# A change to a kernel

A Trainium2 kernel in raw Bass for eight cores. Each change is traced through the code before it is run; then its result is given, and at the end why.

## The inputs

From the reference program:

~~~python
kernel_name = 'mk_conv_preact_d2_conv_nchw128_c6f1c3'
~~~

The reference program's inputs, by name, type and shape, before any split over the cores:

~~~text
x: float32 [104, 128, 16, 16]
L0_conv_w_in: float32 [384, 128]
L0_conv_b_in: float32 [384]
L0_conv_w_out: float32 [128, 128]
L0_conv_b_out: float32 [128]
L1_conv_w_down: float32 [128, 128, 9]
L1_conv_w_up: float32 [128, 128, 9]
L1_conv_w_right: float32 [128, 128, 9]
L1_conv_w_left: float32 [128, 128, 9]
~~~

## The kernel

This version passes the check below. Parts that the changes do not touch are left out, as marked.

~~~python
from contextlib import ExitStack
import numpy as np
import concourse.bass as bass
from concourse import mybir
F32 = mybir.dt.float32
F32R = mybir.dt.float32r
ACT = mybir.ActivationFunctionType
ALU = mybir.AluOpType
AX = mybir.AxisListType
IMAGES, C, SIDE = 104, 128, 16
L = SIDE * SIDE
T = 26
B = IMAGES // T
CORES = 8
HEADS = 4
DH = C // HEADS
# ... lines 17 to 19 left out
STEPS = SIDE - 1
# ... lines 21 to 23 left out
PAIRS = TAPS // 2
QT = L // 128
UNITS = HEADS * QT
PARTS = 3 * DH
ROWS = PARTS + 2
# ... lines 29 to 35 stand in the diff
        angles += [(45 * j, -90 + 45 * i) for j in range(8)]
    angles = np.array(angles)
    d = np.abs(angles.reshape(T, 1, 2) - angles.reshape(1, T, 2))
    d = np.sum(np.minimum(d, 360 - d), axis=2)
    near = d == 45
# ... lines 41 to 50 left out
NEAR = neighbours()
ORDER = [25, 18, 19, 0, 10, 20, 11, 21, 12, 3, 13, 4, 2]
OWN = len(ORDER)
assert sorted(ORDER + [opposite(m) for m in ORDER]) == list(range(T))
for _m in range(T):
    assert sorted(opposite(n) for n in NEAR[_m]) == sorted(NEAR[opposite(_m)])
PREP = []
for _m in ORDER:
    PREP += [n for n in [_m] + NEAR[_m] if n not in PREP]
N = len(PREP)
QUERY = [PREP.index(m) for m in ORDER]
KEYS = [[PREP.index(n) for n in NEAR[m]] for m in ORDER]
assert all(len(n) in (3, 4) for n in KEYS)
NEEDS = [max(KEYS[p] + [QUERY[p]]) for p in range(OWN)]
# ... lines 65 to 104 stand in the diff
Y_TABLES = [slice(0, FULL), slice(FULL, OWN)]
Y_STAGE_SLOTS = (97, 99, 101)
FIRST_PAIRS_SLOT = 92
FIRST_ROWS = 4
# ... lines 109 to 125 stand in the diff
def sum_groups(p):
    tiles = range(2 * len(KEYS[p]))
    if p < OWN - 2:
        return [(tiles[0:4], POOL), (tiles[4:], POOL)]
    if p == OWN - 2:
# ... lines 131 to 154 left out
def live(p):
    return 0 <= p < OWN
def scored_at(s):
# ... lines 158 to 160 left out
    last = 2 * len(KEYS[p]) - 1
# ... lines 162 to 167 left out
def values_at(s):
    last = 2 * len(KEYS[OWN - 1]) - 1
# ... lines 170 to 173 left out
def at_least(engine, semaphore, count):
    if count > 0:
        engine.wait_ge(semaphore, count)
def build(nc, x, small, w_sweep, out):
# ... lines 178 to 180 left out
    with ctx:
        def sem(name):
            return ctx.enter_context(nc.semaphore(name))
        def sb(stack, name, shape, dt=F32):
            return stack.enter_context(nc.sbuf_tensor(name, shape, dt))
        cst = sb(ctx, "cst", [128, SMALL])
        minus_unit = sb(ctx, "minus_unit", [128, 128])
        ones = sb(ctx, "ones", [128, DH])
        out_bias = sb(ctx, "out_bias", [128, 1])
        x_all = sb(ctx, "x_all", [128, N, L])
        y_all = sb(ctx, "y_all", [128, OWN, L])
        w_first = sb(ctx, "w_first", [128, TAPS * C])
        stats = sb(ctx, "stats", [128, N, 6])
        stats_y = sb(ctx, "stats_y", [128, OWN, 6])
        work = sb(ctx, "work", [128, 7, N])
        norm = sb(ctx, "norm", [128, 2, N])
        norm_y = sb(ctx, "norm_y", [128, 2, OWN])
        warm = sb(ctx, "warm", [128, 512])
        table_in = sb(ctx, "table_in", [128, 2])
        parts = sb(attention, "parts", [128, PARTS_RING, 4, L], F32R)
        kstack = sb(attention, "kstack", [128, PLACES, HEADS, L], F32R)
        v = sb(attention, "v", [128, PLACES, QT * C])
        probs = sb(attention, "probs", [128, P_RING, HEADS * L])
        sums = sb(attention, "sums", [128, S_RING, HEADS * L])
        qstack = sb(attention, "qstack", [128, Q_RING, HEADS, L], F32R)
# ... lines 206 to 208 left out
        max_rows = sb(attention, "max_rows", [2 * UNITS, 2, 128], F32R)
# ... lines 210 to 216 left out
        before = sb(ctx, "before", [128, 2, 2, HALF * OWN])
# ... lines 218 to 221 left out
        ps_t = [ctx.enter_context(nc.psum_tensor(f"ps_t{i}", [128, 512], F32)) for i in range(2)]
        ps_m = [ctx.enter_context(nc.psum_tensor(f"ps_m{i}", [128, 512], F32)) for i in range(M_RING)]
        ps_o = [ctx.enter_context(nc.psum_tensor(f"ps_o{i}", [128, 512], F32)) for i in range(2)]
        ps_k = ctx.enter_context(nc.psum_tensor("ps_k", [128, 512], F32))
        ps_max = ps_k[0:2 * UNITS, 0:128]
        s_small = [sem(f"constants_loaded{i}") for i in range(2)]
        s_x = [sem(f"x_loaded{i}") for i in range(N)]
# ... lines 229 to 234 left out
        s_link = sem("dve_step")
        s_mean = sem("channel_means_made")
        s_var = sem("channel_variances_made")
        s_veps = sem("group_variance_plus_eps_made")
        s_ob = sem("value_bias_projected")
        s_ob2 = sem("output_bias_made")
        s_avg = sem("group_average_made")
# ... lines 242 to 247 stand in the diff
        s_vp = sem("v_projected")
        s_v = sem("v_copied")
        s_wr = [sem(f"k_parts_written{i}") for i in range(N)]
        s_wq = [sem(f"q_parts_written{i}") for i in range(N)]
        s_ks = [sem(f"keys_stacked{i}") for i in range(N)]
        s_qs = [sem(f"query_stacked{i}") for i in range(Q_RING)]
# ... lines 254 to 258 left out
        s_mc = sem("max_rows_copied")
        s_mk = [sem(f"max_stacked{i}") for i in range(2)]
# ... lines 261 to 282 left out
        s_sum = sem("evens_and_odds_added")
        s_kept = sem("even_positions_kept")
        s_pre = sem("last_column_prepared")
        s_oc = sem("output_column_made")
        s_out = sem("out_stored")
# ... lines 288 to 319 stand in the diff
            return (ps_m + ps_t)[(m - LAST_SCORES) % (M_RING + 2)], m - M_RING - 1 if m >= LAST_SCORES + M_RING else 0
        def last_in(bank_of, bank, j):
            return max([i + 1 for i in range(j) if bank_of(i) is bank], default=0)
        def line(d, at):
            return state[:, at, :, :] if d < 2 else state[:, :, at, :]
# ... lines 325 to 347 left out
        def add_tiles(engine, adder, s):
# ... lines 349 to 352 left out
            if begins:
                at_least(engine, s_d, products)
                first = probs[:, (tile - 1) % P_RING, :]
            else:
                engine.wait_ge(s_add[adder], before)
                first = sums[:, place, :]
            engine.tensor_tensor(sums[:, place, :], first, probs[:, tile % P_RING, :], ALU.add).then_inc(s_add[adder], 1)
        @block.sync
        def _(sp):
            sp.dma_start(x_all[:, 0, :], x[:, 0, :]).then_inc(s_x[0], 16)
            sp.dma_start(x_all[:, 1, :], x[:, 1, :]).then_inc(s_x[1], 16)
            sp.dma_start(x_all[:, 2, :], x[:, 2, :]).then_inc(s_x[2], 16)
            sp.dma_start(x_all[:, 3, :], x[:, 3, :]).then_inc(s_x[3], 16)
            sp.dma_start(cst[:, AVG:SMALL], small[:, AVG:SMALL]).then_inc(s_small[0], 16)
# ... lines 367 to 381 stand in the diff
                            sp.wait_ge(s_t, 2 * units_until(p - Q_RING))
                        for row, first, stop in ((0, 2, 3), (1, 2, 4)):
                            sp.dma_start(stack_rows(qstack, p % Q_RING, row, stop - first),
                                         stacked(QUERY[p], first, stop)).then_inc(s_qs[p % Q_RING], 16)
                for j in range(N):
                    if s != STACK_SLOT[j]:
                        continue
                    sp.wait_ge(s_wr[j], 16)
                    if BEFORE[j] is not None:
                        sp.wait_ge(s_t, 2 * units_until(LAST_USE[BEFORE[j]]))
                    for row, first, stop in ((0, 0, 2), (2, 0, 1)):
# ... lines 393 to 404 stand in the diff
            sp.dma_start(w_later[:, :, :], w_sweep[:, 1:4, :]).then_inc(s_w2, 16)
            for k, (lo, hi) in enumerate(OUT_GROUPS):
                if lo == 0:
                    sp.wait_ge(s_even, number(4 * STEPS))
                    sp.wait_ge(s_odd, 4 * STEPS)
                else:
                    sp.wait_ge(s_oc, 2 * (SIDE - lo))
                sp.dma_start(out[:, lo:hi, :], out_cols[:, lo:hi, :, :].rearrange("c w h i -> c w (h i)")
                             ).then_inc(s_out, 16)
            sp.wait_ge(s_out, 16 * len(OUT_GROUPS))
        @block.gpsimd
        def _(pool):
            pool.memset(ones[:, :], 1.0).then_inc(s_ones, 1)
            for k in range(PLACES):
                pool.wait_ge(s_ones, k + 1)
                pool.memset(kstack[PARTS:ROWS, k, :, :].bitcast(F32), 1.0).then_inc(s_ones, 1)
            pool.wait_ge(s_ones, PLACES + 1)
            def add_pairs(d, first, stop):
                w = taps(d).rearrange("c (k o) -> c k o", o=C)
                nc.gpsimd.tensor_tensor(w_pairs[:, d, first:stop, :], w[:, 2 * first + 1:2 * stop:2, :],
                                        w[:, 2 * first + 2:2 * stop + 1:2, :], ALU.add).then_inc(s_wp, stop - first)
# ... lines 426 to 443 left out
            nc.gpsimd.tensor_tensor(line(3, 0), line(3, 0), y_line(3, 0), ALU.add).then_inc(s_pre, 1)
            for j in range(STEPS):
                at, k = place(3, j), number(3 * STEPS + j)
                pool.wait_ge(s_even, k)
                nc.gpsimd.tensor_tensor(evens(out_cols[:, at, :, :]), by_position(before[:, k % 2, 0, :]),
                                        evens(y_line(3, at)), ALU.add).then_inc(s_oc, 1)
                pool.wait_ge(s_odd, 3 * STEPS + j)
                nc.gpsimd.tensor_tensor(odds(out_cols[:, at, :, :]), odds(line(3, at)),
                                        odds(y_line(3, at)), ALU.add).then_inc(s_oc, 1)
        @block.scalar
        def _(act):
            def square_root(which, images):
                act.wait_ge(s_veps, which + 1)
# ... lines 457 to 469 stand in the diff
                        act.wait_ge(s_t, 2 * n + half + 1)
                        if half == 0 and n >= P_RING:
                            act.wait_ge(s_pv, n - P_RING + 1)
                            user, uses = TILE_FREE[n - P_RING]
                            act.wait_ge(s_d if user == NONE else s_add[user], uses)
                        nc.scalar.activation(probs[:, n % P_RING, 512 * half:512 * half + 512],
                                             score_bank(2 * n + half)[0][:, :], ACT.Exp, scale=SCALE).then_inc(s_e, 1)
                if r == MAX_AT and live(i + 1):
                    p = i + 1
# ... lines 479 to 501 stand in the diff
                    if BEFORE[j] is not None:
                        act.wait_ge(s_pv, units_until(LAST_USE[BEFORE[j]]))
                    nc.scalar.activation(v[:, PLACE[j], :], v_bank(j)[:, 0:QT * C], ACT.Copy).then_inc(s_v, 1)
                if s == 8 * OWN:
                    nc.scalar.activation(table_in[:, 1:2], table_in[:, 0:1], ACT.Sqrt)
            def normalise(i, rows):
                columns = y_all[:, i, :].rearrange("c (h w) -> c h w", w=SIDE)
                nc.scalar.activation(state[:, rows, :, i], columns[:, rows, :], ACT.Identity,
                                     scale=norm_y[:, 0, i:i + 1], bias=norm_y[:, 1, i:i + 1]).then_inc(s_cols, 1)
            square_root(Y_TABLE, Y_TABLES[0])
            parts_stored(act)
            act.wait_ge(s_norm, Y_TABLE + 1)
# ... lines 514 to 516 left out
            act.wait_ge(s_norm, Y_TABLE + 2)
# ... lines 518 to 522 left out
        def _(dve):
            vec = nc.vector
            vec.memset(warm[:, :], 1.0).then_inc(s_warm, 1)
            vec.memset(table_in[:, :], 1.0).then_inc(s_warm, 1)
# ... lines 527 to 532 left out
            def norm_tables(which, stage, images, stat_of, table):
                both, var, veps, root, scratch, t2, r = (work[:, i, images] for i in range(7))
                stat = [stat_of[:, images, k] for k in range(6)]
                scale, bias = table[:, 0, images], table[:, 1, images]
                n = images.stop - images.start
                bank = average_bank(which)
                avg_both, avg_var = bank[:, 0:n], bank[:, 32:32 + n]
                if stage == 0:
                    dve.wait_ge(s_st if which >= Y_TABLE else s_stat, images.stop)
                    vec.tensor_tensor(both, stat[1], stat[4], ALU.add).then_inc(s_mean, 1)
                    vec.tensor_tensor(scratch, stat[2], stat[5], ALU.add)
                    link(vec.tensor_tensor(t2, stat[1], stat[4], ALU.subtract))
                    link(vec.tensor_tensor(t2, t2, t2, ALU.mult))
                    link(vec.scalar_tensor_tensor(var, scratch, 4.0 / L, t2, ALU.mult, ALU.add))
                elif stage == 1:
                    dve.wait_ge(s_avg, 2 * which + 1)
                    link(vec.tensor_tensor(t2, both, avg_both, ALU.subtract))
                    link(vec.tensor_tensor(scratch, t2, t2, ALU.mult))
                    vec.tensor_tensor(var, scratch, var, ALU.add).then_inc(s_var, 1)
                elif stage == 2:
                    dve.wait_ge(s_avg, 2 * which + 2)
                    vec.tensor_scalar(veps, avg_var, 0.25, EPS, ALU.mult, ALU.add).then_inc(s_veps, 1)
                else:
                    dve.wait_ge(s_rt, which + 1)
                    link(vec.reciprocal(r, root))
                    link(vec.scalar_tensor_tensor(scratch, r, -0.5, veps, ALU.mult, ALU.mult))
                    link(vec.tensor_tensor(scratch, scratch, r, ALU.mult))
                    link(vec.scalar_tensor_tensor(scale, scratch, 1.5, r, ALU.add, ALU.mult))
                    vec.scalar_tensor_tensor(bias, avg_both, -0.5, scale, ALU.mult, ALU.mult).then_inc(s_norm, 1)
            def statistics(images):
                for j in images:
                    dve.wait_ge(s_x[x_dma(j)], 16)
                    vec.bn_stats(stats[:, j, :], x_all[:, j, :]).then_inc(s_stat, 1)
            def row_maxima(p, w, half):
                n = len(KEYS[p][2 * half:2 * half + 2])
                m = 2 * (UNITS * p + w) + half
# ... lines 569 to 594 stand in the diff
                if live(q):
                    row_maxima(q, w, 0)
                if live(q):
                    row_maxima(q, w, 1)
                if r == 3 and live(i + 1):
                    p = i + 1
                    dve.wait_ge(s_mr, 2 * UNITS * (p + 1))
                    at_least(dve, s_mt, p - 1)
# ... lines 603 to 608 stand in the diff
                    vec.bn_stats(stats_y[:, p, :], y_all[:, p, :]).then_inc(s_st, 1)
                for half in range(2):
                    p = query_at(s, INVERT_AT[half])
                    if p is not None and not last_query(p):
                        lo = L // 2 * half
# ... lines 614 to 622 left out
                if p is not None and not last_query(p):
                    dve.wait_ge(s_rc, 2 * p + 2)
                    at_least(dve, s_op, p - 1)
                    vec.tensor_tensor(attn[:, p % 2, :], ps_o[p % 2][:, 0:L], recip[:, :], ALU.mult).then_inc(s_n, 1)
                p = query_at(s, Y_AT)
                if p is not None and not last_query(p):
                    dve.wait_ge(s_op, p + 1)
                    dve.wait_ge(s_ob2, 1)
                    vec.scalar_tensor_tensor(y_all[:, p, :], ps_o[p % 2][:, 0:L], out_bias[:, 0:1], x_all[:, QUERY[p], :],
                                             ALU.add, ALU.add).then_inc(s_y, 1)
# ... lines 633 to 662 left out
            for step in range(1, 4 * STEPS + 1):
                d, j = (step - 1) // STEPS, (step - 1) % STEPS + 1
                at, k, last = place(d, j), number(step), step == 4 * STEPS
# ... lines 666 to 686 left out
                vec.tensor_tensor(even_sum[:, :], conv_o[:, 0:HALF * OWN], even_conv[:, :], ALU.add).then_inc(s_es, 1)
# ... lines 688 to 690 left out
                vec.scalar_tensor_tensor(evens(out_cols[:, at, :, :]) if last else by_position(before[:, k % 2, 0, :]),
                                         by_position(even_sum[:, :]), 0.0, evens(line(d, at)),
                                         ALU.max, ALU.add).then_inc(s_even, 1)
                vec.tensor_tensor(odd_rest[:, :], conv_o[:, OWN:(HALF + 1) * OWN], even_conv[:, :], ALU.add).then_inc(s_or, 1)
                dve.wait_ge(s_ps, step)
                dve.wait_ge(s_or, step)
                vec.tensor_tensor(odd_conv[:, :], conv_s, odd_rest[:, :], ALU.subtract).then_inc(s_os, 1)
                dve.wait_ge(s_os, step)
                vec.scalar_tensor_tensor(odds(out_cols[:, at, :, :] if last else line(d, at)), by_position(odd_conv[:, :]), 0.0,
                                         odds(line(d, at)), ALU.max, ALU.add).then_inc(s_odd, 1)
                if not last:
                    dve.wait_ge(s_odd, step)
                    vec.tensor_tensor(by_position(before[:, k % 2, 1, :]), by_position(before[:, k % 2, 0, :]),
                                      odds(line(d, at)), ALU.add).then_inc(s_sum, 1)
        @block.tensor
        def _(pe):
            mm = nc.tensor.matmul
            def group_average(which, k, images):
                n = images.stop - images.start
                pe.wait_ge((s_mean, s_var)[k], which + 1)
                mm(average_bank(which)[:, 32 * k:32 * k + n], cst[:, AVG:AVG + 128], work[:, k, images],
                   start=True, stop=True).then_inc(s_avg, 1)
# ... lines 713 to 720 stand in the diff
                              qstack[0:PARTS, p % Q_RING, h, 128 * qt:128 * qt + 128],
                              kstack[0:PARTS, PLACE[j], h, :], start=True, stop=True)
                last.then_inc(s_ms, 1)
            def scores(p, u, half):
                n = UNIT0[p] + u
                j, kt = KEYS[p][u // 2], u % 2
                bank, emptied = score_bank(2 * n + half)
# ... lines 728 to 730 left out
                for k in range(2):
                    last = mm(bank[:, L * k:L * k + L],
                              kstack[0:ROWS, PLACE[j], 2 * half + k, 128 * kt:128 * kt + 128],
                              qstack[0:ROWS, p % Q_RING, 2 * half + k, :], start=True, stop=True)
                last.then_inc(s_t, 1)
            def max_rows_product(p, s):
                pe.wait_ge(s_mp, 2 * (p + 1))
                pe.wait_ge(s_v, last_in(v_bank, ps_k, sum(at < s for at in VALUE_SLOT)))
# ... lines 739 to 743 left out
                mm(ps_max, max_parts[:, p % 2, 0:2 * UNITS], minus_unit[:, :], start=False, stop=True).then_inc(s_mt, 1)
            def row_sums(products):
                for p, at, adder, added, ends in products:
# ... lines 747 to 751 left out
                    for h in range(HEADS):
                        last = mm(ps_o[p % 2][DH * h:DH * h + DH, L:2 * L], ones[:, :], tile[:, L * h:L * h + L],
                                  start=False, stop=ends, skip_group_check=True)
                    last.then_inc(s_d, 1)
            def keep_warm(times, bank):
                for _ in range(times):
                    mm(bank[:, :], warm[:, 0:128], warm[:, :], start=True, stop=True)
# ... lines 759 to 786 stand in the diff
                    if live(q):
                        row_scores(q, w, half)
                for p, u in scored_at(s)[1:]:
                    scores(p, u, 0)
                    scores(p, u, 1)
                row_sums([product for product in SUM_PRODUCTS.get(s, ()) if product[2] == NONE])
                for p, u in values_at(s):
                    if live(p) and u < 2 * len(KEYS[p]):
# ... lines 795 to 801 stand in the diff
                        pe.wait_ge(s_e, 2 * n + 2)
                        for h in range(HEADS):
                            last = mm(ps_o[p % 2][DH * h:DH * h + DH, 0:L],
                                      v[:, PLACE[j], C * kt + DH * h:C * kt + DH * h + DH],
                                      probs[:, n % P_RING, L * h:L * h + L],
                                      start=(u == 0), stop=(u == 2 * len(KEYS[p]) - 1), skip_group_check=True)
                        last.then_inc(s_pv, 1)
# ... lines 809 to 814 stand in the diff
                if p is not None and not last_query(p):
                    pe.wait_ge(s_n, p + 1)
                    mm(ps_o[p % 2][:, 0:L], cst[:, W_O:W_O + 128], attn[:, p % 2, :],
                       start=True, stop=True).then_inc(s_op, 1)
                if s in VALUE_SLOT:
                    j = VALUE_SLOT[s]
# ... lines 821 to 850 stand in the diff
                pe.wait_ge(s_n, OWN + half)
                mm(ps_t[half][:, 0:L // 2], cst[:, W_O:W_O + 128], attn[:, (OWN - 1) % 2, L // 2 * half:L // 2 * (half + 1)],
                   start=True, stop=True).then_inc(s_op, 1)
            keep_warm(WARM_LAST[1], ps_m[0])
# ... lines 855 to 858 left out
            for step in range(1, 4 * STEPS + 1):
# ... lines 860 to 883 left out
                for i in range(TAPS // 2 + 1):
                    tap_at, shift = (i + 1) % (PAIRS + 1), (i + 1) % (PAIRS + 1) - PAIRS // 2
                    lo, hi = max(0, -shift), HALF - max(0, shift)
                    last = strips(by_position(conv_e)[:, lo:hi, :], tap(2 * tap_at), line_evens[:, lo + shift:hi + shift, :],
# ... lines 888 to 891 left out
                for i in range(PAIRS):
# ... lines 893 to 898 left out
                    last = strips(conv_o[:, lo:hi, :], tap(2 * i + 1), line_odds[:, lo + shift:hi + shift, :],
                                  i == 0, i == PAIRS - 1)
                last.then_inc(s_po, 1)
# ... lines 902 to 904 left out
def core_images(core):
    sample, half = divmod(core, 2)
    return [sample * T + (opposite(m) if half else m) for m in PREP]
def kernel(x, L0_conv_w_in, L0_conv_b_in, L0_conv_w_out, L0_conv_b_out,
# ... lines 909 to 912 left out
    average = np.kron(np.eye(C // GROUP, dtype=np.float32), np.full((GROUP, GROUP), 1.0 / GROUP, np.float32))
    by_channel = np.arange(C).reshape(HEADS, DH).T.reshape(C)
    orders = [by_channel, by_channel, np.arange(C)]
    b_in = np.asarray(L0_conv_b_in).reshape(3, C)
    small = np.concatenate(
# ... lines 918 to 924 stand in the diff
    images = np.asarray(x).reshape(IMAGES, C, L)
    maps = [{"x_dram": np.ascontiguousarray(images[core_images(core)].transpose(1, 0, 2)),
             "small_dram": small, "sweep_dram": sweeps} for core in range(CORES)]
    nc = _bacc.Bacc("TRN2", target_bir_lowering=False, num_devices=CORES)
    args = [nc.dram_tensor(name, a.shape, F32, kind="ExternalInput").ap() for name, a in maps[0].items()]
# ... lines 930 to 933 left out
    for core in range(CORES):
# ... lines 935 to 939 left out
~~~

## The check

Each version is built for the chip and then run in the instruction-level simulator with its race detector on. The run must end, and the outputs must be finite and agree with the reference within bounds. A version can fail by a data race, a semaphore race, a deadlock, NaN or inf, wrong values, a read of memory that it has not written, or a refusal by the build. The simulator fills memory that was never written with NaN and refuses most reads of bytes that still belong to an earlier tile.

## Change 1, to the kernel above

~~~diff
--- before.py
+++ after.py
@@ -29,7 +29,8 @@
 EPS = 1e-5
 W_Q, W_K, W_V, W_O, AVG, IDENT, BIAS = 0, 128, 256, 384, 512, 640, 768
 B_Q, B_K, B_V, B_O = BIAS, BIAS + 1, BIAS + 2, BIAS + 3
-SMALL = BIAS + 4
+STACK_BIAS = BIAS + 4
+SMALL = STACK_BIAS + 2 * HEADS
 def neighbours():
     angles = [(0, 90), (0, -90)]
     for i in range(1, 4):
@@ -65,40 +66,38 @@
 LAST_USE = [max(p for p in range(OWN) if j in KEYS[p]) for j in range(N)]
 UNIT0 = [2 * sum(len(n) for n in KEYS[:p]) for p in range(OWN + 1)]
 AHEAD = 12
-PREP_SLOT = [-43, -42, -41, -40, -36, -34, -32, -30, -5, -4, -3, 5, 13, 21, 29, 37, 45, 53, 61, 69]
-AT = {s: j for j, s in enumerate(PREP_SLOT)}
-FIRST_SLOT, LAST_SLOT = -44, 8 * OWN + 20
+FIRST_SLOT, LAST_SLOT = -12, 8 * OWN + 20
+FIRST_WRITE_SLOT = -40
 URGENT = NEEDS[0] + 1
-EARLY = sum(s < 0 for s in PREP_SLOT)
-LO_SLOT = [s + 3 for s in PREP_SLOT]
-VALUE_SLOT = {s + (5 if j < URGENT else 2 if j < EARLY else 4): j for j, s in enumerate(PREP_SLOT)}
-COPY_SLOT = {s + (6 if j < URGENT else 3 if j < EARLY else 5): j for j, s in enumerate(PREP_SLOT)}
+BY_SLOT = max(KEYS[1]) + 1
+assert 0 not in KEYS[0] and QUERY[0] == 0 and QUERY[1] in KEYS[0] and BY_SLOT == 7
+STACKS = [(QUERY[0], 1)] + [(j, 0) for j in KEYS[0]]
+K_JOB = [j not in KEYS[0] for j in range(N)]
+Q_JOB = [j in QUERY and j != QUERY[0] for j in range(N)]
+JOBS = [j for j in range(N) if K_JOB[j] or Q_JOB[j]]
+assert JOBS[:3] == [0, QUERY[1], URGENT]
+def jobs_until(j):
+    return sum(m <= j for m in JOBS)
+PREP_SLOT = [None] * BY_SLOT + [-12, -10, -5, -4, 5, 13, 21, 29, 37, 45, 53, 61, 69]
+AT = {s: j for j, s in enumerate(PREP_SLOT) if s is not None}
+EARLY = sum(s is None or s < 0 for s in PREP_SLOT)
+LO_AT = {s + 3: j for s, j in AT.items()}
+VALUE_SLOT = {-12: 0, -11: 1, -10: 2, -9: 3, -8: 4, -7: 5, -6: 6, -5: 7, -3: 8, -2: 9, -1: 10}
+VALUE_SLOT.update({s + 4: j for s, j in AT.items() if j >= EARLY})
+COPY_SLOT = {s + 1: j for s, j in VALUE_SLOT.items()}
 assert len(VALUE_SLOT) == len(COPY_SLOT) == N
-K_WRITE_SLOT = [s + 4 for s in PREP_SLOT]
-Q_WRITE_SLOT = [s + 4 for s in PREP_SLOT]
-STACK_SLOT = [s + 9 for s in PREP_SLOT]
-QUERY_SLOT = [max(8 * p - 22, PREP_SLOT[QUERY[p]] + 9) for p in range(OWN)]
-assert 0 not in KEYS[0] and QUERY[0] == 0 and QUERY[1] < URGENT and NEEDS[1] == URGENT + 2
-Q_WRITE_SLOT[0], QUERY_SLOT[0] = -40, -36
-K_WRITE_SLOT[1:URGENT] = range(-39, -40 + URGENT)
-STACK_SLOT[1:URGENT] = range(-35, -36 + URGENT)
-K_WRITE_SLOT[0], Q_WRITE_SLOT[QUERY[1]] = -31, -30
-K_WRITE_SLOT[URGENT:URGENT + 3] = -31, -29, -28
-STACK_SLOT[0], QUERY_SLOT[1] = -29, -28
-STACK_SLOT[URGENT:URGENT + 3] = -27, -26, -25
-Q_WRITE_SLOT[URGENT:URGENT + 4] = -21, -20, -24, -19
-K_WRITE_SLOT[URGENT + 3], STACK_SLOT[URGENT + 3] = -23, -22
-assert all(STACK_SLOT[j] <= 8 * p - AHEAD for p in range(OWN) for j in KEYS[p])
-assert all(QUERY_SLOT[p] <= 8 * p - AHEAD for p in range(OWN))
-TABLES = [slice(0, URGENT), slice(URGENT, 8), slice(8, N)]
-STAGE_SLOTS = [(FIRST_SLOT,) * 4, (-41, -40, -39, -38), (-28, -27, -26, -25)]
-STAGES_AT = {s: [(t, k) for t, slots in enumerate(STAGE_SLOTS) for k in range(4) if slots[k] == s]
-             for slots in STAGE_SLOTS for s in slots}
+K_WRITE_SLOT = [-40, None, None, None, -38, -37, -35, -31, -29, 0, 1] + [s + 4 for s in PREP_SLOT[EARLY:]]
+Q_WRITE_SLOT = [None, None, -39, None, -25, -1, -30, 3, 2, None, 3] + [s + 4 for s in PREP_SLOT[EARLY:]]
+STACK_SLOT = [-37, None, None, None, -34, -33, -32, -28, -1, 3, 6] + [s + 9 for s in PREP_SLOT[EARLY:]]
+QUERY_SLOT = [None, -36, -27, -24] + [max(8 * p - 22, Q_WRITE_SLOT[QUERY[p]] + 5) for p in range(4, OWN)]
+assert all(STACK_SLOT[j] <= 8 * p - AHEAD for p in range(3, OWN) for j in KEYS[p] if K_JOB[j])
+assert all(QUERY_SLOT[p] <= 8 * p - AHEAD for p in range(1, OWN))
+TABLES = [slice(0, URGENT), slice(URGENT, EARLY), slice(EARLY, N)]
+LAST_STAGES = {-5: 0, -4: 1, -3: 2, -1: 3}
+LAST_ROOT_SLOT = -2
 TABLE_OF = [1 + t for j in range(N) for t, images in enumerate(TABLES) if images.start <= j < images.stop]
-assert all(PREP_SLOT[j] > STAGE_SLOTS[TABLE_OF[j] - 1][3] for j in range(N))
-STATISTICS = {FIRST_SLOT: range(URGENT), -42: range(URGENT, 8), -37: range(8, 11), -36: range(11, 14),
-              -35: range(14, 16), -34: range(16, 18), -32: range(18, N)}
-assert sorted(sum((list(r) for r in STATISTICS.values()), [])) == list(range(N))
+STATISTICS = {-12: range(11, 12), -11: range(12, 13), -10: range(13, 14), -9: range(14, 15), -5: range(15, N)}
+assert sorted(sum((list(r) for r in STATISTICS.values()), [])) == list(range(EARLY, N))
 INVERT_AT, DIVIDE_AT, PROJECT_AT, Y_AT, Y_STATISTICS_AT = (11, 12), 13, 14, 15, 16
 UNIT_SLOT = -7
 FULL = OWN - 2
@@ -109,17 +108,18 @@
 PAIRS_FROM = 4
 MAX_AT = 5
 assert all((s - MAX_AT) % 8 == 0 for s in PREP_SLOT[EARLY:])
+ACT_ROWS = 2
 PLACE, BEFORE = [], []
 _busy = []
 for _j in range(N):
-    _free = [k for k, m in enumerate(_busy) if 8 * LAST_USE[m] + 10 < PREP_SLOT[_j]]
+    _free = [k for k, m in enumerate(_busy) if PREP_SLOT[_j] is not None and 8 * LAST_USE[m] + 10 < PREP_SLOT[_j]]
     _k = _free[0] if _free else len(_busy)
     BEFORE.append(_busy[_k] if _free else None)
     _busy[_k:_k + 1] = [_j]
     PLACE.append(_k)
 PLACES = len(_busy)
 P_RING, S_RING, Q_RING, G_RING, PARTS_RING, M_RING = 6, 2, 4, 4, 8, 3
-WARM_UP = (4, (1, 2), (0, 0), (1, 0))
+WARM_UP = (4, (1, 2))
 WARM_LAST = (1, 1, 1, 2)
 LAST_SCORES = 2 * (UNIT0[OWN - 2] + 8 * 2 - AHEAD)
 POOL, VECTOR, NONE = range(3)
@@ -242,6 +242,9 @@
         s_rt = sem("square_root_made")
         s_norm = sem("norm_tables_made")
         s_g = sem("g_made")
+        s_sp = sem("stacked_parts_projected")
+        s_sh = sem("stacked_hi_parts_made")
+        s_sl = sem("stacked_lo_parts_made")
         s_kq = sem("k_and_q_projected")
         s_hi = sem("hi_parts_made")
         s_lo = sem("lo_parts_made")
@@ -288,32 +291,43 @@
         Y_TABLE = len(TABLES)
         block = ctx.enter_context(nc.Block())
         def average_bank(which):
-            return ps_k if which >= Y_TABLE else ps_m[M_RING - 1]
+            return ps_k[:, 0:64] if which >= Y_TABLE else ps_k[:, L:L + 64]
+        def g_of(j):
+            return probs[:, j // HEADS, L * (j % HEADS):L * (j % HEADS) + L] if j < EARLY else g[:, j % G_RING, :]
+        def stack_bank(u):
+            return (ps_t + ps_m)[u % 4]
+        def stack_head(n, h):
+            j, query = STACKS[n]
+            return qstack[0:PARTS, 0, h, :] if query else kstack[0:PARTS, PLACE[j], h, :]
+        def stack_bias(n, h, rows):
+            return cst[rows, STACK_BIAS + HEADS * STACKS[n][1] + h:STACK_BIAS + HEADS * STACKS[n][1] + h + 1]
         def pair_weights(d, i):
             return w_pairs[:, d, i, :]
         def parts_stored(engine):
             for j in range(N - PARTS_RING, N):
                 engine.wait_ge(s_wr[j], 16)
-                if own(j):
+                if Q_JOB[j]:
                     engine.wait_ge(s_wq[j], 16)
         def last_query(p):
             return p == OWN - 1
         def x_dma(j):
             return j if j < 4 else j - j % 4
-        def own(j):
-            return j in QUERY
         def units_until(p):
             return UNIT0[p + 1]
         def kq_bank(j):
-            if j < URGENT:
-                return (ps_t + ps_m[0:2])[j]
-            return ps_o[0] if j == EARLY - 1 else ps_t[j % 2] if j < EARLY else ps_k
+            if j < URGENT or j == EARLY - 1:
+                return ps_o[0]
+            return ps_t[j % 2] if j < EARLY else ps_k
+        def jobs_before(j):
+            return max([jobs_until(m) for m in JOBS if m < j and kq_bank(m) is kq_bank(j)], default=0)
         def v_bank(j):
             return ps_o[1] if j < EARLY and (j % 2 == (j < EARLY - 3)) else ps_k
         def stacked(j, first, stop):
             return parts_dram[j, first:stop].rearrange("k (d h) l -> (k d) (h l)", h=HEADS)
         def stack_rows(stack, at, row, parts):
             return stack[DH * row:DH * (row + parts), at, :, :].bitcast(F32).rearrange("r h l -> r (h l)")
+        def stacked_max(p):
+            return qstack[PARTS:ROWS, p % Q_RING, :, :].bitcast(F32).rearrange("p h (k l) -> p (h k) l", l=128)
         def score_bank(m):
             if m < LAST_SCORES:
                 return ps_t[m % 2], m - 1
@@ -367,15 +381,15 @@
             sp.dma_start(cst[:, 0:AVG], small[:, 0:AVG]).then_inc(s_small[1], 16)
             for j in range(4, N, 4):
                 sp.dma_start(x_all[:, j:j + 4, :], x[:, j:j + 4, :]).then_inc(s_x[j], 16)
-            for s in range(FIRST_SLOT, LAST_SLOT):
+            for s in range(FIRST_WRITE_SLOT, LAST_SLOT):
                 for first, slots, written in ((0, K_WRITE_SLOT, s_wr), (2, Q_WRITE_SLOT, s_wq)):
                     for j in range(N):
-                        if s == slots[j] and (first == 0 or own(j)):
-                            sp.wait_ge(s_lo, j + 1)
+                        if s == slots[j] and (K_JOB, Q_JOB)[first // 2][j]:
+                            sp.wait_ge(s_lo, jobs_until(j))
                             sp.dma_start(parts_dram[j, first:first + 2].rearrange("k c l -> c k l"),
                                          parts[:, j % PARTS_RING, first:first + 2, :].bitcast(F32)
                                          ).then_inc(written[j], 16)
-                for p in range(OWN):
+                for p in range(1, OWN):
                     if s == QUERY_SLOT[p]:
                         sp.wait_ge(s_wq[QUERY[p]], 16)
                         if p >= Q_RING:
@@ -393,12 +407,10 @@
                         sp.dma_start(stack_rows(kstack, PLACE[j], row, stop - first),
                                      stacked(j, first, stop)).then_inc(s_ks[j], 16)
                 i, r = divmod(s, 8)
-                if r == MAX_AT and live(i + 1):
+                if r == MAX_AT and live(i + 1) and i + 1 >= ACT_ROWS:
                     p = i + 1
                     sp.wait_ge(s_mc, p + 1)
-                    sp.dma_start(qstack[PARTS:ROWS, p % Q_RING, :, :].bitcast(F32)
-                                 .rearrange("p h (k l) -> p (h k) l", l=128),
-                                 max_rows[:, p % 2, :].bitcast(F32)).then_inc(s_mk[p % 2], 16)
+                    sp.dma_start(stacked_max(p), max_rows[:, p % 2, :].bitcast(F32)).then_inc(s_mk[p % 2], 16)
                 if s == 8:
                     sp.dma_start(w_first[:, :], w_sweep[:, 0, :]).then_inc(s_w, 16)
             sp.wait_ge(s_st, OWN)
@@ -457,13 +469,55 @@
                 nc.scalar.activation(work[:, 3, images], work[:, 2, images], ACT.Sqrt).then_inc(s_rt, 1)
             act.wait_ge(s_warm, 2)
             nc.scalar.activation(table_in[:, 1:2], table_in[:, 0:1], ACT.Sqrt)
+            def make_g(j):
+                act.wait_ge(s_norm, TABLE_OF[j])
+                if j >= EARLY:
+                    at_least(act, s_vp, j - G_RING + 1 if j - G_RING >= EARLY else 0)
+                nc.scalar.activation(g_of(j), x_all[:, j, :], ACT.Identity,
+                                     scale=norm[:, 0, j:j + 1], bias=norm[:, 1, j:j + 1]).then_inc(s_g, 1)
+            def stacked_hi(u):
+                n, heads = u // 2, range(2 * (u % 2), 2 * (u % 2) + 2)
+                act.wait_ge(s_sp, u + 1)
+                for k, h in enumerate(heads):
+                    last = nc.scalar.activation(stack_head(n, h), stack_bank(u)[0:PARTS, L * k:L * k + L], ACT.Identity,
+                                                bias=stack_bias(n, h, slice(0, PARTS)))
+                last.then_inc(s_sh, 1)
+            def hi_parts(j):
+                act.wait_ge(s_kq, jobs_until(j))
+                if j >= PARTS_RING:
+                    if K_JOB[j - PARTS_RING]:
+                        act.wait_ge(s_wr[j - PARTS_RING], 16)
+                    if Q_JOB[j - PARTS_RING]:
+                        act.wait_ge(s_wq[j - PARTS_RING], 16)
+                for k, bias in [(0, B_K)] * K_JOB[j] + [(1, B_Q)] * Q_JOB[j]:
+                    last = nc.scalar.activation(parts[:, j % PARTS_RING, 2 * k, :], kq_bank(j)[:, L * k:L * k + L],
+                                                ACT.Identity, bias=cst[:, bias:bias + 1])
+                last.then_inc(s_hi, 1)
+            square_root(0, TABLES[0])
+            for j in range(URGENT):
+                make_g(j)
+            stacked_hi(0)
+            stacked_hi(1)
+            hi_parts(0)
+            stacked_hi(2)
+            stacked_hi(3)
+            square_root(1, TABLES[1])
+            stacked_hi(4)
+            stacked_hi(5)
+            hi_parts(QUERY[1])
+            make_g(4)
+            stacked_hi(6)
+            stacked_hi(7)
+            make_g(5)
+            make_g(6)
+            hi_parts(4)
+            hi_parts(5)
+            hi_parts(6)
             for s in range(FIRST_SLOT, LAST_SLOT):
                 i, r = divmod(s, 8)
-                for t, stage in STAGES_AT.get(s, ()):
-                    if stage == 2:
-                        square_root(t, TABLES[t])
-                        if t == len(TABLES) - 1:
-                            nc.scalar.activation(table_in[:, 1:2], table_in[:, 0:1], ACT.Exp)
+                if s == LAST_ROOT_SLOT:
+                    square_root(2, TABLES[2])
+                    nc.scalar.activation(table_in[:, 1:2], table_in[:, 0:1], ACT.Exp)
                 if live(i) and r < 2 * len(KEYS[i]):
                     n = UNIT0[i] + r
                     for half in range(2):
@@ -479,23 +533,14 @@
                     act.wait_ge(s_mt, p + 1)
                     at_least(act, s_mk[p % 2], 16 * (p // 2))
                     nc.scalar.activation(max_rows[:, p % 2, :], ps_max, ACT.Copy).then_inc(s_mc, 1)
+                if r == MAX_AT and live(i + 1) and i + 1 < ACT_ROWS:
+                    p = i + 1
+                    act.wait_ge(s_mc, p + 1)
+                    act.dma_start(stacked_max(p), max_rows[:, p % 2, :].bitcast(F32)).then_inc(s_mk[p % 2], 16)
                 if s in AT:
-                    j = AT[s]
-                    act.wait_ge(s_norm, TABLE_OF[j])
-                    at_least(act, s_vp, j - G_RING + 1)
-                    nc.scalar.activation(g[:, j % G_RING, :], x_all[:, j, :], ACT.Identity,
-                                         scale=norm[:, 0, j:j + 1], bias=norm[:, 1, j:j + 1]).then_inc(s_g, 1)
+                    make_g(AT[s])
                 if s - 2 in AT:
-                    j = AT[s - 2]
-                    act.wait_ge(s_kq, j + 1)
-                    if j >= PARTS_RING:
-                        act.wait_ge(s_wr[j - PARTS_RING], 16)
-                        if own(j - PARTS_RING):
-                            act.wait_ge(s_wq[j - PARTS_RING], 16)
-                    for k, bias in enumerate((B_K, B_Q) if own(j) else (B_K,)):
-                        last = nc.scalar.activation(parts[:, j % PARTS_RING, 2 * k, :], kq_bank(j)[:, L * k:L * k + L],
-                                                    ACT.Identity, bias=cst[:, bias:bias + 1])
-                    last.then_inc(s_hi, 1)
+                    hi_parts(AT[s - 2])
                 if s in COPY_SLOT:
                     j = COPY_SLOT[s]
                     act.wait_ge(s_vp, j + 1)
@@ -569,26 +614,49 @@
                 dve.wait_ge(s_ms, m + 1)
                 vec.tensor_reduce(row_max[:, p % 2, w, half:half + 1], ps_m[m % M_RING][:, 0:n * L],
                                   AX.X, ALU.max).then_inc(s_mr, 1)
+            def stacked_lo(u):
+                n, heads = u // 2, range(2 * (u % 2), 2 * (u % 2) + 2)
+                rows = slice(2 * DH, 3 * DH) if STACKS[n][1] else slice(DH, 2 * DH)
+                dve.wait_ge(s_sh, u + 1)
+                for k, h in enumerate(heads):
+                    last = vec.scalar_tensor_tensor(stack_head(n, h)[rows], stack_bank(u)[rows, L * k:L * k + L],
+                                                    stack_bias(n, h, rows), stack_head(n, h)[rows].bitcast(F32),
+                                                    ALU.add, ALU.subtract)
+                last.then_inc(s_sl, 1)
+            def lo_parts(j):
+                dve.wait_ge(s_hi, jobs_until(j))
+                for k, bias in [(0, B_K)] * K_JOB[j] + [(1, B_Q)] * Q_JOB[j]:
+                    last = vec.scalar_tensor_tensor(
+                        parts[:, j % PARTS_RING, 2 * k + 1, :], kq_bank(j)[:, L * k:L * k + L], cst[:, bias:bias + 1],
+                        parts[:, j % PARTS_RING, 2 * k, :].bitcast(F32), ALU.add, ALU.subtract)
+                last.then_inc(s_lo, 1)
+            statistics(range(URGENT))
+            for stage in range(4):
+                norm_tables(0, stage, TABLES[0], stats, norm)
+            dve.wait_ge(s_ob, 1)
+            vec.tensor_scalar(out_bias[:, :], ps_k[:, 0:1], cst[:, B_O:B_O + 1], None, ALU.add).then_inc(s_ob2, 1)
+            statistics(range(URGENT, EARLY))
+            norm_tables(1, 0, TABLES[1], stats, norm)
+            stacked_lo(0)
+            stacked_lo(1)
+            norm_tables(1, 1, TABLES[1], stats, norm)
+            lo_parts(0)
+            norm_tables(1, 2, TABLES[1], stats, norm)
+            stacked_lo(2)
+            stacked_lo(3)
+            norm_tables(1, 3, TABLES[1], stats, norm)
+            stacked_lo(4)
+            stacked_lo(5)
+            lo_parts(QUERY[1])
+            stacked_lo(6)
+            stacked_lo(7)
+            lo_parts(4)
+            lo_parts(5)
+            lo_parts(6)
             for s in range(FIRST_SLOT, LAST_SLOT):
                 i, r = divmod(s, 8)
-                if s == FIRST_SLOT:
-                    statistics(STATISTICS[s])
-                for t, stage in STAGES_AT.get(s, ()):
-                    norm_tables(t, stage, TABLES[t], stats, norm)
-                for j in range(N):
-                    if s != LO_SLOT[j]:
-                        continue
-                    dve.wait_ge(s_hi, j + 1)
-                    for k, bias in enumerate((B_K, B_Q) if own(j) else (B_K,)):
-                        last = vec.scalar_tensor_tensor(
-                            parts[:, j % PARTS_RING, 2 * k + 1, :], kq_bank(j)[:, L * k:L * k + L], cst[:, bias:bias + 1],
-                            parts[:, j % PARTS_RING, 2 * k, :].bitcast(F32), ALU.add, ALU.subtract)
-                    last.then_inc(s_lo, 1)
-                if s > FIRST_SLOT:
-                    statistics(STATISTICS.get(s, ()))
-                if s == FIRST_SLOT:
-                    dve.wait_ge(s_ob, 1)
-                    vec.tensor_scalar(out_bias[:, :], ps_k[:, 0:1], cst[:, B_O:B_O + 1], None, ALU.add).then_inc(s_ob2, 1)
+                if s in LO_AT:
+                    lo_parts(LO_AT[s])
                 if s == UNIT_SLOT:
                     vec.tensor_scalar(minus_unit[:, :], cst[:, IDENT:IDENT + 128], -1.0, None, ALU.mult).then_inc(s_unit, 1)
                 q, w = divmod(s + AHEAD, 8)
@@ -603,6 +671,9 @@
                     for rounded in (True, False):
                         to = max_parts[:, p % 2, UNITS:2 * UNITS].bitcast(F32R) if rounded else max_parts[:, p % 2, 2 * UNITS:]
                         vec.tensor_reduce(to, row_max[:, p % 2, :, :], AX.X, ALU.max, negate=True).then_inc(s_mp, 1)
+                statistics(STATISTICS.get(s, ()))
+                if s in LAST_STAGES:
+                    norm_tables(2, LAST_STAGES[s], TABLES[2], stats, norm)
                 p = query_at(s, Y_STATISTICS_AT)
                 if p is not None and not last_query(p):
                     dve.wait_ge(s_y, p + 1)
@@ -713,8 +784,6 @@
             def row_scores(p, w, half):
                 h, qt = divmod(w, QT)
                 m = 2 * (UNITS * p + w) + half
-                if m == M_RING - 1:
-                    pe.wait_ge(s_norm, len(TABLES))
                 at_least(pe, s_mr, m - M_RING + 1)
                 for k, j in enumerate(KEYS[p][2 * half:2 * half + 2]):
                     last = mm(ps_m[m % M_RING][:, L * k:L * k + L],
@@ -759,28 +828,68 @@
             pe.wait_ge(s_warm, 1)
             keep_warm(WARM_UP[0], ps_o[0])
             pe.wait_ge(s_small[0], 16)
+            def stacked_parts(n):
+                j, query = STACKS[n]
+                weights = W_Q if query else W_K
+                pe.wait_ge(s_g, j + 1)
+                for half in range(2):
+                    u = 2 * n + half
+                    at_least(pe, s_sl, u - 3)
+                    for k in range(2):
+                        h = 2 * half + k
+                        for row in range(0, PARTS, DH):
+                            last = mm(stack_bank(u)[row:row + DH, L * k:L * k + L], cst[:, weights + h:weights + C:HEADS],
+                                      g_of(j), start=True, stop=True)
+                    last.then_inc(s_sp, 1)
+            def k_and_q(j):
+                if j < EARLY:
+                    at_least(pe, s_lo, jobs_before(j))
+                else:
+                    pe.wait_ge(s_v, last_in(v_bank, ps_k, j))
+                pe.wait_ge(s_g, j + 1)
+                bank = kq_bank(j)
+                if K_JOB[j]:
+                    last = mm(bank[:, 0:L], cst[:, W_K:W_K + 128], g_of(j), start=True, stop=True)
+                if Q_JOB[j]:
+                    last = mm(bank[:, L:2 * L], cst[:, W_Q:W_Q + 128], g_of(j), start=True, stop=True)
+                last.then_inc(s_kq, 1)
+            for k in range(2):
+                group_average(0, k, TABLES[0])
+                if k == 0:
+                    pe.wait_ge(s_small[1], 16)
+                    mm(ps_k[:, 0:1], cst[:, W_O:W_O + 128], cst[:, B_V:B_V + 1],
+                       start=True, stop=True).then_inc(s_ob, 1)
+                keep_warm(WARM_UP[1][k], ps_o[0])
+            pe.wait_ge(s_small[1], 16)
+            stacked_parts(0)
+            k_and_q(0)
+            group_average(1, 0, TABLES[1])
+            stacked_parts(1)
+            group_average(1, 1, TABLES[1])
+            stacked_parts(2)
+            k_and_q(QUERY[1])
+            stacked_parts(3)
+            pe.wait_ge(s_sl, 6)
+            k_and_q(4)
+            k_and_q(5)
+            k_and_q(6)
             for s in range(FIRST_SLOT, LAST_SLOT):
                 i, r = divmod(s, 8)
-                for t, stage in STAGES_AT.get(s, ()):
-                    if stage < 2:
-                        group_average(t, stage, TABLES[t])
-                        if t == stage == 0:
-                            pe.wait_ge(s_small[1], 16)
-                            mm(ps_k[:, 0:1], cst[:, W_O:W_O + 128], cst[:, B_V:B_V + 1],
-                               start=True, stop=True).then_inc(s_ob, 1)
-                        keep_warm(WARM_UP[1 + t][stage], ps_o[0])
                 q, w = divmod(s + AHEAD, 8)
                 if (q, w) == (1, 0):
                     max_rows_product(0, s)
                 if live(q) and w == 0:
+                    if q == 0:
+                        pe.wait_ge(s_sl, 2 * len(STACKS))
                     for j in KEYS[q]:
-                        pe.wait_ge(s_ks[j], 32)
-                    pe.wait_ge(s_qs[q % Q_RING], 32 * (q // Q_RING + 1))
+                        if K_JOB[j]:
+                            pe.wait_ge(s_ks[j], 32)
+                    at_least(pe, s_qs[q % Q_RING], 32 * (q // Q_RING + (q % Q_RING > 0)))
                 if live(i) and r == 0:
                     pe.wait_ge(s_mk[i % 2], 16 * (i // 2 + 1))
                     pe.wait_ge(s_ones, 1 + max(PLACE[m] + 1 for m in KEYS[i]))
                     if i == 0:
-                        pe.wait_ge(s_lo, EARLY - 1)
+                        pe.wait_ge(s_lo, jobs_until(EARLY - 2))
                 for half in range(2):
                     for p, u in scored_at(s)[:1]:
                         scores(p, u, half)
@@ -795,7 +904,7 @@
                         n = UNIT0[p] + u
                         j, kt = KEYS[p][u // 2], u % 2
                         if n == 0:
-                            pe.wait_ge(s_lo, EARLY)
+                            pe.wait_ge(s_lo, jobs_until(EARLY - 1))
                         if u == 0:
                             at_least(pe, s_y, p - 1)
                             pe.wait_ge(s_v, max(NEEDS[p] + 1, EARLY))
@@ -809,6 +918,8 @@
                 row_sums([product for product in SUM_PRODUCTS.get(s, ()) if product[2] != NONE])
                 if r == MAX_AT and live(i + 1) and i + 1 > 0:
                     max_rows_product(i + 1, s)
+                if LAST_STAGES.get(s, 2) < 2:
+                    group_average(2, LAST_STAGES[s], TABLES[2])
                 if s - 1 in Y_STAGE_SLOTS[0:2]:
                     group_average(Y_TABLE, Y_STAGE_SLOTS.index(s - 1), Y_TABLES[0])
                 p = query_at(s, PROJECT_AT)
@@ -821,30 +932,19 @@
                     if j < EARLY:
                         at_least(pe, s_v, last_in(v_bank, v_bank(j), j))
                     else:
-                        pe.wait_ge(s_lo, j + 1)
+                        pe.wait_ge(s_lo, jobs_until(j))
                     if j == 0:
                         pe.wait_ge(s_ob2, 1)
                     if j == EARLY - 2:
                         pe.wait_ge(s_mc, 1)
                     for kt in range(QT):
-                        last = mm(v_bank(j)[:, C * kt:C * kt + C], g[:, j % G_RING, 128 * kt:128 * kt + 128],
+                        last = mm(v_bank(j)[:, C * kt:C * kt + C], g_of(j)[:, 128 * kt:128 * kt + 128],
                                   cst[:, W_V:W_V + 128], start=True, stop=True)
                     last.then_inc(s_vp, 1)
                 if s - 1 in AT:
-                    j = AT[s - 1]
-                    if j == 0:
-                        pe.wait_ge(s_small[1], 16)
-                    if j < EARLY:
-                        at_least(pe, s_lo, last_in(kq_bank, kq_bank(j), j))
-                    else:
-                        pe.wait_ge(s_v, last_in(v_bank, ps_k, j))
+                    if AT[s - 1] >= EARLY:
                         pe.wait_ge(s_mc, min(OWN, (s - MAX_AT) // 8 + 2))
-                    pe.wait_ge(s_g, j + 1)
-                    bank = kq_bank(j)
-                    last = mm(bank[:, 0:L], cst[:, W_K:W_K + 128], g[:, j % G_RING, :], start=True, stop=True)
-                    if own(j):
-                        last = mm(bank[:, L:2 * L], cst[:, W_Q:W_Q + 128], g[:, j % G_RING, :], start=True, stop=True)
-                    last.then_inc(s_kq, 1)
+                    k_and_q(AT[s - 1])
             pe.wait_ge(s_e, 2 * UNIT0[OWN])
             keep_warm(WARM_LAST[0], ps_m[0])
             for half in range(2):
@@ -918,7 +1018,8 @@
         [w_in[C * i:C * i + C][order].T for i, order in enumerate(orders)]
         + [np.asarray(L0_conv_w_out).T, average, np.eye(128, dtype=np.float32)]
         + [b_in[i][order].reshape(C, 1) for i, order in enumerate(orders)]
-        + [np.asarray(L0_conv_b_out).reshape(C, 1)], axis=1)
+        + [np.asarray(L0_conv_b_out).reshape(C, 1)]
+        + [np.tile(b_in[i].reshape(HEADS, DH).T, (C // DH, 1)) for i in (1, 0)], axis=1)
     small = np.ascontiguousarray(small)
     sweeps = np.stack([np.asarray(w) for w in (L1_conv_w_down, L1_conv_w_up, L1_conv_w_right, L1_conv_w_left)])
     sweeps = np.ascontiguousarray(sweeps.transpose(2, 0, 3, 1).reshape(C, 4, TAPS * C))
~~~

### Trace

1. The diff, in order.
 - Constants: `STACK_BIAS`, `SMALL` 772 → 780.
 - Schedule: `JOBS`, slot lists, `LAST_STAGES`, loop start -12 and SP start -40.
 - `ACT_ROWS`, `PLACE` guard, shorter `WARM_UP`.
 - Semaphores `s_sp`, `s_sh`, `s_sl`.
 - Banks: `average_bank` moves from `ps_m[2]` to `ps_k[:, 256:320]`; early g moves into `probs`; `stack_bank` is new and `kq_bank` is changed.
 - SP: writes counted by jobs; max rows of p < 2 move to ACT.
 - ACT, DVE and PE: prologues for query 0 and its keys, then the loop.
 - Host: two tiled bias blocks appended.

2. Counts. `PREP_SLOT` holds 7 None and 13 slots, so N = 20 and EARLY = 11. The four urgent images are j = 0..3, `STACKS` has 4 entries and u runs 0..7. QUERY[1] = 2 by its write slot. JOBS = 0, 2, 4, 5, ..., so `jobs_until` gives 1, 2, 3, 4, 5 for j = 0, 2, 4, 5, 6. DVE calls `lo_parts` in the order 0, 2, 4, 5, 6, then 7 onward through `LO_AT`, and ACT's `hi_parts` has the same order. The counts agree.

3. Does the direct stack hold the same rows as the DMA stack? `by_channel` puts channel 32h+d at column 4d+h, so `weights + h : weights + C : HEADS` selects head h. The key DMA places hi, lo, hi; the query DMA places hi, hi, lo. `stacked_lo` rewrites rows 32:64 for a key and 64:96 for a query, which matches. The bias blocks are appended in order (1, 0), K first, and `HEADS * STACKS[n][1]` picks them. Output rows start at 0, 32 and 64 with 32 columns, and ACT and DVE slices start at quadrants. F32R outputs are written by ACT and DVE as such. The layout is right.

4. Can the prologue deadlock? PE: u0, u1, k_and_q(0), average(1,0), u2, u3, average(1,1), u4 (s_sl 1), u5 (2), k_and_q(2) (s_lo 1), u6 (3), u7 (4), then s_sl 6. DVE makes s_sl 1 and 2 before waiting for s_avg 3, s_lo 1 before waiting for s_avg 4, then s_sl 3..6. ACT supplies s_sh 1, 2, s_hi 1, s_sh 3, 4, and then `square_root(1)` needs s_veps 2, which DVE makes before `stacked_lo(2)`. No cycle.

5. Is bank reuse among the stacks ordered? u and u+4 share a bank, and `at_least(pe, s_sl, u - 3)` at u = 4 asks for 1, that is lo of u0. k_and_q(4) enters ps_t[0] after s_sl 6 covers u4; k_and_q(6) waits s_lo 3. ps_m[0] and ps_m[1] are entered by row scores after s_sl 8. These close.

6. Do g tiles in `probs` survive? j = 0..10 fill places 0..2. The last PE read is the value product of j = 10 at slot -1. The score waits sit at slot 0, and Exp of n = 0 waits s_t 1, incremented by a later matmul. The Trainium skill's TensorE page states that matmuls complete in program order, so the overwrite follows the reads. `make_g(11)` returns to `g`, and its ring wait is zero until j = 15, which waits s_vp 12. This closes.

7. Transfers and waits. SP passes K0 (s_lo 1), Q2 (2), K4, stack 0, query 1, then K5 and K6 and their stacks, before K7 needs slot -9's lo. PE needs KEYS[1] only at slot -4, so nothing circles. Query ring: q = 0 waits nothing, q = 1 waits 32, q = 4 waits 32 and q = 5 waits 64. ACT's max-row DMA waits s_mc p+1 before reading. Ring 0's s_mk gains 16 from ACT and later 16 from SP, after s_mc 3.

8. The last table. Statistics through 19 finish before stage 0 at -5. PE averages at -5 and -4; s_veps 3 arrives at -3, the root at -2, and stage 3 at -1. `make_g(11)` at slot 5 has s_norm 3. The removed `s_norm` wait protected ps_m[2], which no longer holds averages.

9. What does the new home of the averages meet? For table 0, PE writes `ps_k[:, 256:...]` and increments s_avg to 1. DVE then passes `dve.wait_ge(s_avg, 1)` and reads `avg_both` from ps_k. PE, next in its own queue, passes `s_small[1]` and runs `mm(ps_k[:, 0:1], ...)` with `s_ob`. Is there a wait between that DVE read and this matmul? PE's next DVE-dependent wait is `s_var` in `group_average(0, 1)`, after the matmul. `s_ob` orders only DVE's later read of column 0. So nothing orders them; the columns are disjoint, the bank is one and all quadrants are shared. Formerly the average sat in ps_m[2], apart from this product.

10. Does this recur? At slot -3 ACT copies `ps_max` from ps_k while DVE's stage 2 reads `avg_var` there, with no mutual wait. At slot -2 PE writes v of j = 9 into ps_k (v_bank(9) is ps_k), waiting s_mc 1 and s_v, not s_veps 3, while DVE's stage 2 reads `avg_var`. ACT's copy of j = 9 meets DVE's stage 3 read of `avg_both`. The Trainium skill's PSUM page says that any two engines in one bank and quadrant collide even on disjoint columns, reads with reads included, and that guarding must be by bank. Byte ranges alone would be clean: 0:256 against 256:320.

11. Weighing. Stack layout, counts, g storage and the queues close. What remains is the unordered sharing of ps_k, first met by the output-bias product beside DVE's first average read, where both engines are released by nearly the same event. A byte-only detector would let it through; a bank-level one reports it early. The forecast is a PSUM bank conflict, with real doubt about the detector's granularity.

Verdict before the run: it fails with a data race (chance of passing: 50 in 100).

### Result

The version failed with a data race.

~~~text
PsumBankConflict: PSUM bank conflict (core 0): DVE READ(ps_k) and the earlier PE WRITE(ps_k) both use PSUM bank 7, partitions 0-31, and nothing orders them: the earlier instruction is PE instruction #6 and engine DVE is only synchronized with PE instructions through #5.
Prior Instruction I-3366 :  PE Matmult wait:S[constants_loaded1]>=16 out=[dt.float32@ps_k_set:[[512, 128], [1, 1]]] in=[dt.float32@cst_set+770:[[780, 128], [1, 1]], dt.float32@cst_set+384:[[780, 128], [1, 128]]] start_tensor_calc=True stop_tensor_calc=True tile_size=(128, 128) tile_position=(0, 0)  update:S[value_bias_projected]++1
Current Instruction I-1504 : DVE TensorTensor wait:S[group_average_made]>=1 out=[dt.float32@work_set+100:[[140, 128], [1, 4]]] in=[dt.float32@work_set:[[140, 128], [1, 4]], dt.float32@ps_k_set+256:[[512, 128], [1, 4]]] op=AluOpType.subtract  update:S[dve_step]++1
~~~

## Trying a fix

Step 9 found this: DVE I-1504 reads ps_k+256 after s_avg 1 while PE instruction #6, I-3366, writes ps_k column 0 in bank 7. Step 10 names some of the repeats. Tables 0 and 1 need ps_m[2]; table 2 needs idle ps_t[0], held until s_norm 3.

~~~diff
--- before.py
+++ after.py
@@ -292,5 +292,7 @@
         block = ctx.enter_context(nc.Block())
         def average_bank(which):
-            return ps_k[:, 0:64] if which >= Y_TABLE else ps_k[:, L:L + 64]
+            if which >= Y_TABLE:
+                return ps_k[:, 0:64]
+            return ps_t[0] if which == Y_TABLE - 1 else ps_m[M_RING - 1]
         def g_of(j):
             return probs[:, j // HEADS, L * (j % HEADS):L * (j % HEADS) + L] if j < EARLY else g[:, j % G_RING, :]
@@ -891,4 +893,5 @@
                     if i == 0:
                         pe.wait_ge(s_lo, jobs_until(EARLY - 2))
+                        pe.wait_ge(s_norm, len(TABLES))
                 for half in range(2):
                     for p, u in scored_at(s)[:1]:
~~~

No stack uses ps_m[2], and s_sl 8 follows table 1's last read before row scores arrive. In ps_t[0], s_mean 3 follows the lo parts of image 8, and slot 0 waits s_norm 3, which DVE makes at slot -1 without needing slot 0. The risk is a score before slot 0 through the left-out scored_at, or a second fault in the new prologue that the first conflict hid. Chance of passing: 80 in 100.

The patched version passed the check.

The run confirms that the patched version builds and passes the check; it was not run on a chip. The patch cures the fault: the averages of tables 0 to 2 leave `ps_k`, and the direct stacks and early g tiles in `probs` stay. It gives up any overlap of table 2's last stages with the first scores. That these scores begin at slot 0 is a guess at the left-out `scored_at`. Neither hunk ran alone.

## Why change 1 failed

The rule that decides the case is in the message and in the Trainium skill's PSUM page: accesses by different engines must be ordered per bank and quadrant, not per address. The kernel before the change was protected by placement: its averages lay in `ps_m[M_RING - 1]`, and the removed `s_norm` wait kept the row scores out of that bank. On a chip the two accesses can overlap; the PSUM page then gives `PSUM_COLLISION` and wrong read data. No chip run shows this case.

The trace in hindsight. Step 9 decided it and names the exact pair in the message. Step 7 is false in one order: "stack 0, query 1, then K5 and K6". K5's write is at slot -37, where writes are issued before stacks, so K5 precedes stack 0 and query 1 (-36); K6 is at -35. Its conclusion is unharmed. Step 11's "released by nearly the same event" is loose: PE's product waits for `s_small[1]` at 16, DVE for `s_avg` at 1, and the product, next in PE's queue, runs directly after the average only if those constants have already landed. Step 6 rests partly on the left-out body of `scored_at`. The result settles step 11's doubt: for two different engines in PSUM the detector works by bank and quadrant, not by bytes. Step 10's later overlaps on `ps_k` with ACT's copies follow from the code but were not reached; the patch removes them too.

To carry over. When a change moves a PSUM result into a bank that other instructions use, list the accesses of different engines to each shared bank and quadrant, and find what orders each pair even where the columns are disjoint.
